# A change to a kernel

A Trainium2 kernel in raw Bass. Each change is traced through the code before it is run; then its result is given, and at the end why.

## The inputs

From the reference program:

~~~python
kernel_name = 'mk_seq_postln_d1_jaxref_r8_3d908b'
~~~

The reference program's inputs, by name, type and shape:

~~~text
L0_attn_x: float32 [4, 1024, 128]
L0_attn_ln_w: float32 [128]
L0_attn_ln_b: float32 [128]
L0_attn_W_in: float32 [128, 512]
L0_attn_conv_w: float32 [256, 1, 4]
L0_attn_conv_b: float32 [256]
L0_attn_W_xproj: float32 [256, 136]
L0_attn_W_dt: float32 [8, 256]
L0_attn_b_dt: float32 [256]
L0_attn_A_log: float32 [256, 64]
L0_attn_D: float32 [256]
L0_attn_W_out: float32 [256, 128]
L0_ffn_router_w: float32 [4, 128, 4]
L0_ffn_router_b: float32 [4, 4]
L0_ffn_ln_g: float32 [4, 4, 128]
L0_ffn_ln_b: float32 [4, 4, 128]
L0_ffn_w1: float32 [4, 4, 128, 512]
L0_ffn_b1: float32 [4, 4, 512]
L0_ffn_w2: float32 [4, 4, 512, 128]
L0_ffn_b2: float32 [4, 4, 128]
~~~

## The kernel

This version passes the check below. Parts that the changes do not touch are left out, as marked.

~~~python
from contextlib import ExitStack
import numpy as np
import concourse.bass as bass
from concourse import mybir
B, L, H = 4, 1024, 128
DI, N, R, KC = 256, 64, 8, 4
NL, E, F = 4, 4, 512
P = 128
HALVES = DI // P
BP = B // 2
TC = 64
NC = L // TC
NCH = BP * NC
DB = 128
NBLK = DI // DB
QD = 16
NQ = DB // QD
GD = 64
QPG = GD // QD
GI = 8
OCT = 8
NOCT = TC // OCT
SEG = TC + 1
# ... lines 24 to 34 left out
NT = NCH
EPS = 1e-5
GT = 4
NG = NT // GT
def build(nc, x, vecs, chan, taps, a_log, ident, w_in, w_xproj, w_dt, w_out,
# ... lines 40 to 51 left out
    x1_d = nc.dram_tensor("x1_d", (NCH, P, H), fp32).ap()
# ... lines 53 to 55 left out
    with ctx:
        def sb(name, shape, dt=fp32):
            return ctx.enter_context(nc.sbuf_tensor(name, shape, dt))
        def sem(name):
            return ctx.enter_context(nc.semaphore(name))
        PS = ctx.enter_context(nc.psum_tensor("PS", [P, 8, 512], fp32))
        ident_s = sb("ident_s", [P, P])
# ... lines 63 to 65 left out
        wout_s = sb("wout_s", [P, HALVES, H])
        rb_s = sb("rb_s", [P, NL * E])
        g_s = sb("g_s", [P, NL * E])
        lb_s = sb("lb_s", [P, NL * E])
        carry = sb("carry", [P, BP, DI])
        diag_s = sb("diag_s", [P, HALVES, P])
        neg_half = sb("neg_half", [P, 4])
        euler = sb("euler", [P, 1])
        ARENA = 39504
# ... lines 75 to 81 left out
        at_, space, limit = [0], [arena], [ARENA]
# ... lines 83 to 94 left out
        def take(*shape):
            return shaped(carve(int(np.prod(shape))), shape)
        def take_bf16(*shape):
            return shaped(carve(int(np.prod(shape)) // 2).bitcast(bf16), shape)
        HB = DB * SEG
        RD, RU = GI * (DB // GI) * TC // 2, TC * DB // 2
        at_[0] = 0
        hb, rhs_d, rhs_u = [], [], []
        for _ in range(NBLK):
            hb.append(take(HB))
            rhs_d.append(take_bf16(DB // GI, GI, TC))
# ... lines 106 to 113 stand in the diff
        ysb = take(DI)
        X1C_AT = at_[0]
        x1c = take(H)
        st_m = take(1, 6)
        mv_m = take(1, 2)
        rs_m = take(1)
# ... lines 120 to 122 left out
        at_[0] = 0
        dB = take(2, GD * SEG)
        dA = take(2, QD * SEG)
        at_[0] = 0
# ... lines 127 to 133 left out
        at_[0] = GD * SEG
# ... lines 135 to 138 left out
        dd, rest, slip, lg, sz_s, part, b_part = ([None, None] for _ in range(7))
        at_[0] = 0
# ... lines 141 to 149 left out
        at_[0] = HB
# ... lines 151 to 154 left out
        at_[0] = HB + RD
# ... lines 156 to 159 left out
        at_[0] = LOWER
        part[1] = [take_bf16(2, 2 * TT) for _ in range(PARTS)]
# ... lines 162 to 165 left out
        at_[0] = LOWER + HB
# ... lines 167 to 169 left out
        at_[0] = LOWER + HB + RD
# ... lines 171 to 173 left out
        assert at_[0] <= 2 * LOWER
        at_[0] = FRONT_END
        part[0] = [take_bf16(2, 2 * TT) for _ in range(PARTS)]
        b_part[0] = [take_bf16(4, 2, N) for _ in range(PARTS)]
        mag = [rest[bb][:, 0].rearrange("p (h t) -> p h t", t=TT) for bb in range(2)]
# ... lines 179 to 201 stand in the diff
        sm = take(GT)
        pr = take(GT, E)
        rank = take(GT, E)
        order = take(GT, E, E)
        selp = take(GT, E)
        comb = take(2, GT * E)
        csum = take(2, GT)
# ... lines 209 to 220 stand in the diff
        p_var = sem("p_var")
        p_rs = sem("p_rs")
        p_eps = sem("p_eps")
        f_var = sem("f_var")
        f_rs = sem("f_rs")
# ... lines 226 to 277 left out
        arg_ready = sem("arg_ready")
        dbp = sem("dbp")
        exp_done = sem("exp_done")
        evac_done = sem("evac_done")
        scan_done = sem("scan_done")
        slot_ready = sem("slot_ready")
        carried = sem("carried")
        y_done = sem("y_done")
        evacuated = sem("evacuated")
        c_spread = sem("c_spread")
# ... lines 288 to 293 stand in the diff
        out_ready = sem("out_ready")
        p_link = sem("p_link")
        post_done = sem("post_done")
        f_g = sem("f_g")
        f_bp = sem("f_bp")
        f_bias = sem("f_bias")
        f_xhT = sem("f_xhT")
        f_xhTs = sem("f_xhTs")
        f_lg = sem("f_lg")
        f_link = sem("f_link")
        f_moments = sem("f_moments")
# ... lines 305 to 307 left out
        f_y = sem("f_y")
# ... lines 309 to 311 left out
        rw_in = sem("rw_in")
        b1_in = sem("b1_in")
        b2_in = sem("b2_in")
        f_weighted = sem("f_weighted")
        f_last = sem("f_last")
        f_xhu = sem("f_xhu")
        f_upper = sem("f_upper")
        f_wp = sem("f_wp")
        f_xn = sem("f_xn")
# ... lines 321 to 324 left out
        f_sum = sem("f_sum")
        f_fin = sem("f_fin")
        f_fl = sem("f_fl")
        f_w = [sem(f"f_w{i}") for i in range(2)]
# ... lines 329 to 334 stand in the diff
        DL_LOADS = 16 * GI
        DU_LOADS = 16 * (OCT + 1)
        F_LOADS = 16 * (E + 1)
        FS0, FY0 = NG * E, 2 * NG * E
        P_LINKS = 2
        HIDDEN = (0, 1, 6)
        WEIGHTS = 16 * 11
        Q_EVACUATE, Q_TURN, Q_GATE, Q_PROJECT, Q_SUM, Q_STATS, Q_AGGREGATE, Q_NORM, Q_STORE, Q_CARRY = \
# ... lines 343 to 357 left out
        def apart(eng):
            eng.sem_inc(passed, 1)
        def tokens(v, c, pair):
            return v[pair * 2:pair * 2 + 2, bass.ds(c * TC, TC), :].rearrange("b t h -> t b h")
        def by_token(v):
            return v.rearrange("p b t -> p t b")
        def by_step(v):
            return v.rearrange("p (t b) -> p t b", b=2)
# ... lines 366 to 371 left out
        def run_blocks(eng, emit):
            for b in range(BP * NBLK):
                emit(0, b // NBLK, b % NBLK, False)
            with eng.Fori(1, NC - 1) as c:
                for b in range(BP * NBLK):
# ... lines 377 to 382 stand in the diff
        def _(sp):
            def load_x(k):
                it, bb = k // 2, k % 2
# ... lines 386 to 413 left out
            def load_products(c, pair, kk):
                it, o = pair * 2 + c // CPT, c % CPT * NOCT
                sp.dma_start(Bst[kk][0:ROWS], b_d[it].rearrange("(o e) b p n -> (e b p) o n", e=OCT)
                             [:, bass.ds(o, NOCT), :]).then_inc(du_in[kk], 16)
# ... lines 418 to 421 left out
            def load_args(c, pair, kk):
                it, t = pair * 2 + c // CPT, c % CPT * TC
                src = dl_d[it].rearrange("b p (k g i) t -> k i (b p) g t", k=NBLK, i=GI)
                for i in range(GI):
                    sp.dma_start(rhs_d[kk][RW * i:RW * i + RW, :, i, :], src[kk, i, :, :, bass.ds(t, TC)]
                                 ).then_inc(dl_in[kk], 16)
# ... lines 428 to 440 stand in the diff
                    load_x(k + 3)
                sp.wait_ge(a_sz, k + 1)
                sp.wait_ge(a_u, k + 1)
# ... lines 444 to 478 left out
            def emit(c, pair, kk, last):
                blk = c * BP * NBLK + pair * NBLK + kk
                chunk = c * BP + pair
                if held(blk) and not last:
                    nc_, np_, nk = (c, pair, 1) if kk == 0 else (c, 1, 0) if pair == 0 else (c + 1, 0, 0)
                    sp.wait_ge(dbp, 2 * QPG * blk)
                    apart(sp)
                    load_products(nc_, np_, nk)
                    sp.wait_ge(arg_ready, NQ * blk)
                    apart(sp)
                    load_args(nc_, np_, nk)
                if kk == 1 and not last:
# ... lines 491 to 522 stand in the diff
                    sp.wait_ge(f_fin, g + 1 + FIN0)
                    apart(sp)
                    for s in range(GT):
                        sp.dma_start(tokens(out, g * 2 + s // 2, s % 2), xo[:, gp, s, :]
                                     ).then_inc(f_out[gp], 16)
            sp.wait_ge(f_out[0], 8 * NT + 64)
            sp.wait_ge(f_out[1], 8 * NT + 64)
        @block.gpsimd
        def _(pool):
# ... lines 532 to 534 left out
            nc.gpsimd.memset(carry[:], 0.0).then_inc(zeroed, 1)
# ... lines 536 to 538 left out
            def rsqrt(rs, asked, answered, count):
                pool.wait_ge(asked, count)
                nc.gpsimd.tensor_tensor(rs, rs, neg_half[:, 0:rs.shape[-1]], ALU.pow).then_inc(answered, 1)
                pool.wait_ge(answered, count)
                apart(pool)
            def chunk_rsqrt(m):
                pool.wait_ge(p_var, m + 1)
                apart(pool)
                nc.gpsimd.tensor_scalar(rs_m, mv_m[:, :, 1], EPS, None, ALU.add).then_inc(p_eps, 1)
                pool.wait_ge(p_eps, m + 1)
                nc.gpsimd.tensor_tensor(rs_m, rs_m, neg_half[:, 0:1], ALU.pow).then_inc(p_rs, 1)
# ... lines 550 to 555 left out
            pool.sem_inc(f_y, FY0)
# ... lines 557 to 578 left out
            for k in range(ITEMS):
# ... lines 580 to 597 left out
                nc.gpsimd.tensor_tensor(b_part[bb][2][:, :, bb, :], b_rest[bb], b_part[bb][1][:, :, bb, :],
                                        ALU.subtract).then_inc(a_blo, 1)
            def slots(group, c, pair, kk, G_):
                blk = c * BP * NBLK + pair * NBLK + kk
                if held(group - 1):
                    pool.wait_ge(scan_done, QPG * (group - 1))
                if held(blk - 3):
                    pool.wait_ge(carried, blk - 3)
                apart(pool)
                d = kk * DB + G_ * GD
                nc.gpsimd.tensor_copy(seg(dB[:, G_])[:, :, 0], carry[:, pair, d:d + GD]).then_inc(slot_ready, 1)
            def spread_c(c, pair):
                chunk = c * BP + pair
                pool.wait_ge(slot_ready, 4 * chunk + 2)
                pool.wait_ge(c_in, 16 * (chunk + 1))
                if held(chunk - 1):
                    pool.wait_ge(y_done, 2 * chunk - 2)
                apart(pool)
                for b in range(2):
                    dst = cd[64 * b:64 * b + 64, pair, :, b:512:34]
                    src = c_in_s[64 * b:64 * b + 64].rearrange("p (g i) -> p g i", i=16)
                    nc.gpsimd.tensor_copy(dst, src).then_inc(c_spread, 1)
                pool.wait_ge(c_spread, 2 * chunk + 2)
                apart(pool)
            def emit(c, pair, kk, last):
                blk = c * BP * NBLK + pair * NBLK + kk
# ... lines 624 to 645 left out
            run_blocks(pool, emit)
            def prepare(l, pair, lp):
                pool.wait_ge(f_w[lp], F_LOADS * (pair + 1))
# ... lines 649 to 661 stand in the diff
                                        ).then_inc(f_rt, 1)
            def stage_scores(n, g, l):
                pool.wait_ge(f_sum, E * n + E)
                pool.wait_ge(f_lm, n + LG0)
                nc.gpsimd.tensor_tensor(scored, X[:, bass.ds(g * GT, GT), :].unsqueeze(2).broadcast_to([P, GT, E, H]),
                                        rw_s[:, bass.ds(l, 1)].broadcast_to([P, GT, E, H]), ALU.mult
                                        ).then_inc(f_scored, 1)
            def stage_bias(n, l, gp):
                pool.wait_ge(f_cw, n + 1)
                pool.wait_ge(f_yb, n + 1)
                nc.gpsimd.tensor_tensor(weighted, b2_s[:, bass.ds(l, 1)].broadcast_to([P, GT, E, H]),
# ... lines 673 to 687 stand in the diff
                    rsqrt(rs_f, f_var, f_rs, n + 3)
                    stage_scores(n + 1, 0 if new else g + 1, new[0] if new else layer[0])
                if new:
                    prepare(*new)
# ... lines 692 to 699 left out
        def _(act):
            act.wait_ge(weights, WEIGHTS)
            nc.scalar.activation(al, al, ACT.Exp).then_inc(a_start, 1)
            def take_xnT(k):
                bb = k % 2
                act.wait_ge(a_tp, k + 1)
                if k > 1:
                    act.wait_ge(a_zp, k - 1)
                    if k // 2 % 2:
                        nc.scalar.activation(xnT[bb][:, 0:KC - 1], xnT[bb][:, TT:], ACT.Identity).then_inc(a_halo, 1)
# ... lines 710 to 712 left out
                nc.scalar.activation(xnT[bb][:, KC - 1:], PS[:, 4 * bb, :], ACT.Identity, bias=vecs_s[:, 1:2],
                                     scale=vecs_s[:, 0:1]).then_inc(a_xnT, 1)
# ... lines 715 to 720 left out
            def first_part_du(k):
                bb = k % 2
                act.wait_ge(a_dut, k + 1)
                nc.scalar.activation(part[bb][0][:, 1, :], PS[:, 4 * bb + 2:4 * bb + 4, :].rearrange("p k d -> p (k d)"),
                                     ACT.Identity).then_inc(a_p0, 1)
            def second_part(k):
                act.wait_ge(a_rest, k + 1)
                nc.scalar.activation(part[k % 2][1], rest[k % 2], ACT.Identity).then_inc(a_p1, 1)
            for k in range(2):
                take_xnT(k)
            for k in range(ITEMS):
# ... lines 732 to 735 left out
                act.wait_ge(a_xip, HALVES * (k + 1))
# ... lines 737 to 756 left out
                nc.scalar.activation(mag[bb], mag[bb], ACT.Exp, scale=-1.0).then_inc(a_mag, 1)
# ... lines 758 to 764 left out
            def exponent(s, half):
                if held(s - 1):
                    act.wait_ge(scan_done, s - 1)
                act.wait_ge(arg_ready, s + 1)
# ... lines 769 to 771 left out
            def take_products(group, G_, r):
                if r == 0 and held(group - 1):
                    act.wait_ge(scan_done, QPG * (group - 1))
                act.wait_ge(dbp, group * QPG + r + 1)
                nc.scalar.activation(seg(dB[:, G_])[:, :, 1 + 2 * OCT * r:1 + 2 * OCT * (r + 1)],
                                     PS[:, 2:4, :].rearrange("p o (t d) -> p d (o t)", d=GD), ACT.Identity
                                     ).then_inc(evac_done, 1)
            def evacuate(c, pair, kk):
                blk, chunk = c * BP * NBLK + pair * NBLK + kk, c * BP + pair
                act.wait_ge(y_done, blk + 1)
                if kk == 0 and held(chunk):
                    act.wait_ge(post_t, chunk)
                nc.scalar.activation(ysb[:, kk * DB:(kk + 1) * DB], PS[:, 4 + kk, 0:DB], ACT.Identity
                                     ).then_inc(evacuated, 1)
            def carry_state(c, pair, kk):
                act.wait_ge(scan_done, NQ * (c * BP * NBLK + pair * NBLK + kk + 1))
                nc.scalar.activation(carry[:, pair, kk * DB:(kk + 1) * DB], seg(hb[kk])[:, :, TC], ACT.Identity
                                     ).then_inc(carried, 1)
            def store_x1(m):
                act.wait_ge(post_done, m + 1)
                act.dma_start(x1_d[m], x1c).then_inc(x1_out, 16)
            def emit(c, pair, kk, last):
                blk, chunk = c * BP * NBLK + pair * NBLK + kk, c * BP + pair
                for q in range(NQ):
# ... lines 796 to 798 left out
                    if q == 0 and not held(blk):
                        second_part(LAST)
                        act.wait_ge(a_blo, ITEMS)
                    if not (last and G_ == 1):
# ... lines 803 to 812 stand in the diff
            for r in range(QPG):
                take_products(0, 0, r)
            first_part_delta(LAST)
# ... lines 816 to 826 stand in the diff
                if isinstance(g, int) and g == 0:
                    act.wait_ge(f_bias, l + 1)
                for e in range(E):
                    act.wait_ge(f_y, FY0 + E * n + e - 1)
# ... lines 831 to 837 left out
        def _(pe):
# ... lines 839 to 917 left out
            def arguments(c, pair, kk, q):
                s = (c * BP * NBLK + pair * NBLK + kk) * NQ + q
                if q == 0:
                    pe.wait_ge(dl_in[kk], DL_LOADS * (c * BP + pair + 1))
# ... lines 922 to 927 left out
                last.then_inc(arg_ready, 1)
            def products(c, pair, kk, G_, r):
                n = ((c * BP * NBLK + pair * NBLK + kk) * 2 + G_) * QPG + r
                if G_ == 0 and r == 0:
                    pe.wait_ge(du_in[kk], DU_LOADS * (c * BP + pair + 1))
                if held(n):
                    pe.wait_ge(evac_done, n)
# ... lines 935 to 938 left out
                last.then_inc(dbp, 1)
            def sum_states(c, pair, kk, part):
                blk, chunk = c * BP * NBLK + pair * NBLK + kk, c * BP + pair
                if part == 0:
                    pe.wait_ge(scan_done, NQ * (blk + 1))
                    if held(blk - 1):
                        pe.wait_ge(evacuated, blk - 1)
                    if kk == 0:
                        pe.wait_ge(c_spread, 2 * chunk + 2)
                for step in range(part * TC // NQ, (part + 1) * TC // NQ):
                    i, j = step // 4, step % 4
                    last = nc.tensor.matmul(PS[32 * j:32 * j + 32, 4 + kk, 0:DB], cd[:, pair, j, 32 * i:32 * i + 32],
                                            seg(hb[kk])[:, :, 1 + 16 * j + i],
                                            start=(i == 0), stop=(i == 15), tile_position=(0, 32 * j))
# ... lines 953 to 971 stand in the diff
                chunk = c * BP + pair
                for q in range(NQ):
                    G_, r = q // QPG, q % QPG
# ... lines 975 to 980 left out
                    elif not last:
                        arguments(*following(c, pair, kk), q + 2 - NQ)
                    if q == Q_TURN and kk == 1 and held(chunk):
# ... lines 984 to 989 stand in the diff
            turn_du(LAST)
            arguments(0, 0, 0, 1)
            pe.wait_ge(diag_done, HALVES)
# ... lines 993 to 1002 stand in the diff
                    last = nc.tensor.transpose(PS[:, 5, s * P:(s + 1) * P], xhs[:, gp, s], ident_s[:])
                last.then_inc(f_xhT, 1)
            def bias_of_offset(l, pair, lp):
# ... lines 1006 to 1012 stand in the diff
            def first(n, lp, gp, e):
                for c in range(GT):
                    i = E * GT * n + GT * e + c
# ... lines 1016 to 1022 left out
            def second(n, lp, e):
                pe.wait_ge(f_gelu, E * GT * n + GT * e + GT + 3)
                pe.wait_ge(f_sum, FS0 + E * n + e - 1)
# ... lines 1026 to 1036 stand in the diff
                n = l * NG + g
                if isinstance(g, int) and g == 0:
# ... lines 1039 to 1044 stand in the diff
                second(n, lp, 0)
                if more:
                    stage_xh(n + 1, 1 - gp)
                first(n, lp, gp, 2)
# ... lines 1049 to 1054 left out
        def _(dve):
            def moments(link, links, src, st, mv, rs, tiles, asked):
                for s in range(tiles):
                    last = nc.vector.bn_stats(st[:, s, :], src(s))
                last.then_inc(link, 1)
                dve.wait_ge(link, links + 1)
                apart(dve)
                for s in range(tiles):
                    last = nc.vector.bn_aggr(mv[:, s, :], st[:, s, :])
                last.then_inc(link, 1)
                dve.wait_ge(link, links + 2)
                nc.vector.tensor_scalar(rs, mv[:, :, 1], EPS, None, ALU.add).then_inc(asked, 1)
            def scaled(src, mv, rs, dst, tiles):
                for s in range(tiles):
                    last = nc.vector.tensor_scalar(dst(s), src(s), mv[:, s, 0:1], rs[:, s:s + 1],
                                                   ALU.subtract, ALU.mult)
                return last
# ... lines 1072 to 1075 left out
            def input_norm(k):
# ... lines 1077 to 1080 left out
                scaled(lambda s: xt[bb][:, s], mv_a[:, bb], rs_a[:, bb], lambda s: xn[bb][:, s], 4).then_inc(a_xn, 1)
            def steps(k):
# ... lines 1083 to 1085 left out
                nc.vector.tensor_tensor(lg[bb], lg[bb], slip[bb], ALU.subtract).then_inc(a_exact, 1)
                dve.wait_ge(a_exact, k + 1)
                dve.wait_ge(a_rl, k + 1)
                nc.vector.tensor_tensor(dd[bb][:, 0], lg[bb], rl[bb], ALU.add).then_inc(a_delta, 1)
                dve.wait_ge(a_delta, k + 1)
                nc.vector.tensor_tensor(dd[bb][:, 1], dd[bb][:, 0], u_s[bb], ALU.mult).then_inc(a_du, 1)
# ... lines 1092 to 1107 left out
            nc.vector.tensor_scalar(al, al, -1.0, None, ALU.mult).then_inc(a_parts, 1)
            dve.wait_ge(a_parts, 1)
            for w in range(PARTS - 1):
                nc.vector.tensor_copy(a_part[w], al).then_inc(a_parts, 1)
                dve.wait_ge(a_parts, 2 * w + 2)
                nc.vector.tensor_tensor(al if w == 0 else a_part[2], al, a_part[w], ALU.subtract).then_inc(a_parts, 1)
# ... lines 1114 to 1118 left out
            for k in range(ITEMS):
# ... lines 1120 to 1136 left out
                nc.vector.tensor_copy(bc_t[bb][0:N], PS[0:N, 4 * bb, :]).then_inc(a_bc, 1)
                dve.wait_ge(a_mag, 2 * k + 2)
                nc.vector.tensor_scalar(one_p[bb], mag[bb], 1.0, None, ALU.add).then_inc(a_onep, 1)
# ... lines 1140 to 1146 left out
                nc.vector.tensor_copy(b_part[bb][0][:, :, bb, :], by_tile(PS[:, 4 * bb + 1, 0:4 * N])).then_inc(a_bhi, 1)
                dve.wait_ge(a_bhi, k + 1)
                nc.vector.tensor_tensor(b_rest[bb], by_tile(PS[:, 4 * bb + 1, 0:4 * N]), b_part[bb][0][:, :, bb, :],
                                        ALU.subtract).then_inc(a_brest, 1)
                if k > 0:
                    dve.wait_ge(a_p1, k)
                    nc.vector.tensor_tensor(part[1 - bb][2], rest[1 - bb], part[1 - bb][1], ALU.subtract
                                            ).then_inc(a_p2, 1)
            steps(LAST)
            dve.wait_ge(a_p2, LAST)
# ... lines 1157 to 1172 stand in the diff
                nc.vector.bn_aggr(mv_m[:, 0, :], st_m[:, 0, :]).then_inc(p_var, 1)
            def chunk_norm(m):
# ... lines 1175 to 1181 stand in the diff
                    G_ = q // QPG
                    if q % QPG == 0:
                        dve.wait_ge(evac_done, QPG * (2 * blk + G_ + 1))
                        dve.wait_ge(slot_ready, 2 * blk + G_ + 1)
# ... lines 1186 to 1192 stand in the diff
                    lo = (q % QPG) * QD * SEG
                    nc.vector.tensor_tensor_scan(hb[kk][:, q * QD * SEG:(q + 1) * QD * SEG], dA[:, q % 2],
                                                 dB[:, G_, lo:lo + QD * SEG], 0.0, ALU.mult, ALU.add
# ... lines 1196 to 1198 left out
                    if kk == 0 and held(chunk - 1):
# ... lines 1200 to 1203 left out
                        if q == Q_AGGREGATE:
                            chunk_aggregate(chunk - 2)
                    if q == Q_NORM and kk == 1 and held(chunk - 1):
                        chunk_norm(chunk - 2)
# ... lines 1208 to 1240 stand in the diff
            def scaled_apart(src, mv, rs, dst, tiles):
                for s in range(tiles):
                    last = nc.vector.scalar_tensor_tensor(dst(s), src(s), mv[:, s, 0:1],
# ... lines 1244 to 1254 stand in the diff
                return v.unsqueeze(2).broadcast_to([P, GT, E])
            def stage_scores(n, l):
                dve.wait_ge(f_scored, n + 1)
                dve.wait_ge(f_rt, n + LG0)
                nc.vector.reduce_sum(lgt, scored, AX.X).then_inc(f_lm, 1)
                dve.wait_ge(f_lm, n + 1 + LG0)
                nc.vector.tensor_tensor(lgt, lgt, rb_s[:, bass.ds(l * E, E)].unsqueeze(1).broadcast_to([P, GT, E]),
                                        ALU.add).then_inc(f_link, 1)
                dve.wait_ge(f_link, n * F_LINKS + 1)
                nc.vector.reduce_max(mx, lgt, AX.X).then_inc(f_link, 1)
                dve.wait_ge(f_link, n * F_LINKS + 2)
                nc.vector.tensor_tensor(lgt, lgt, each(mx), ALU.subtract).then_inc(f_lg, 1)
            def stage_router(n, gp):
                dve.wait_ge(f_rt, n + 1 + LG0)
                nc.vector.reduce_sum(sm, ex, AX.X).then_inc(f_link, 1)
# ... lines 1270 to 1272 left out
                nc.vector.tensor_tensor(pr, ex, each(sm), ALU.mult).then_inc(f_link, 1)
# ... lines 1274 to 1284 left out
                nc.vector.reduce_sum(rank, order.rearrange("p s j e -> p s e j"), AX.X).then_inc(f_link, 1)
                dve.wait_ge(f_link, n * F_LINKS + 7)
                nc.vector.scalar_tensor_tensor(selp, rank, 2.0, pr, ALU.is_lt, ALU.mult).then_inc(f_link, 1)
                dve.wait_ge(f_link, n * F_LINKS + 8)
                nc.vector.reduce_sum(sm, selp, AX.X).then_inc(f_link, 1)
# ... lines 1290 to 1293 left out
                nc.vector.tensor_tensor(cw, selp, each(sm), ALU.mult).then_inc(f_cw, 1)
                dve.wait_ge(f_cw, n + 1)
                nc.vector.reduce_sum(csum[:, gp], cw, AX.X).then_inc(f_cs, 1)
            def sum_bias(n):
# ... lines 1298 to 1302 left out
                nc.vector.tensor_tensor(bias2, weighted[:, :, 0], weighted[:, :, 1], ALU.add).then_inc(f_yb, 1)
# ... lines 1304 to 1310 left out
            def add_expert(n, g, gp, e):
                dve.wait_ge(f_y, FY0 + E * n + e + 1)
                dve.wait_ge(f_x0, n + 2)
                dve.wait_ge(f_sum, FS0 + E * n + e)
                for s in range(GT):
                    last = nc.vector.scalar_tensor_tensor(at(X, g, s), PS[:, 2 + e % 2, s * P:(s + 1) * P],
                                                          comb[:, gp, s * E + e:s * E + e + 1], at(X, g, s),
                                                          ALU.mult, ALU.add)
                last.then_inc(f_sum, 1)
            def split_xh(n, gp):
                dve.wait_ge(f_xhT, n + 1 + XH0)
# ... lines 1322 to 1331 stand in the diff
                dve.wait_ge(x_in, 32)
                dve.wait_ge(f_sum, FS0 + E * (NG * (NL - 1) + g + 1))
                dve.wait_ge(f_fin, g + FIN0)
                tiles = lambda v: v[:, bass.ds(g * GT, GT), :]
                nc.vector.tensor_tensor(xsum_o, tiles(X), tiles(X1), ALU.add).then_inc(f_fl, 1)
                dve.wait_ge(f_fl, g * O_LINKS + 1)
                dve.wait_ge(f_out[gp], 64 * (g // 2) + 64)
                moments(f_fl, g * O_LINKS + 1, lambda s: xsum_o[:, s], st_o, mv_o, rs_o, GT, o_var)
                dve.wait_ge(o_rs, g + 1)
                scaled_apart(lambda s: xsum_o[:, s], mv_o, rs_o, lambda s: xo[:, gp, s], GT).then_inc(f_fin, 1)
# ... lines 1342 to 1353 stand in the diff
                n = l * NG + g
                next_l, _, next_lp = new or layer
                if new:
                    add_bias(next_l, next_lp)
# ... lines 1358 to 1415 left out
~~~

## The check

Each version is built for the chip and then run in the instruction-level simulator with its race detector on. The run must end, and the outputs must be finite and agree with the reference within bounds. A version can fail by a data race, a semaphore race, a deadlock, NaN or inf, wrong values, a read of memory that it has not written, or a refusal by the build. The simulator fills memory that was never written with NaN and refuses most reads of bytes that still belong to an earlier tile.

## Change 1, to the kernel above

~~~diff
--- before.py
+++ after.py
@@ -106,8 +106,11 @@
             rhs_u.append(take_bf16(NOCT, OCT, DB))
         LOWER = HB + RD + RU
         assert at_[0] == 2 * LOWER
+        BST_AT = at_[0]
         Bst = [take_bf16(NOCT, 2 * N) for _ in range(NBLK)]
+        C_IN_AT = at_[0]
         c_in_s = take(TC)
+        USZ_AT = at_[0]
         usz = take(2, HALVES, 2, TC)
         xres = take(H)
         G = take(HALVES, P)
@@ -179,23 +182,29 @@
         one_p = [rest[bb][:, 1].rearrange("p (h t) -> p h t", t=TT) for bb in range(2)]
         space[0], limit[0] = arena, ARENA
         at_[0] = 0
-        w1_s = take(2, E, F)
+        w1_s, w2_s = [None, None], [None, None]
+        X = take(NT, H)
+        w1_s[1] = take(E, F)
+        w2_s[1] = take(E * GT, H)
+        bias1 = take(2, E * GT)
+        assert at_[0] <= HB
+        at_[0] = HB
+        w1_s[0] = take(E, F)
+        w2_s[0] = take(E * GT, H)
+        assert at_[0] == HB + RD
         w1g = take(E, F)
+        rw_s = take(NL, E, H)
+        assert at_[0] == LOWER
         w1p = parts_w1[:].rearrange("p (l w e f) -> p l w e f", l=2, w=2, e=E)
         xhT = parts_xh[:].rearrange("p (g w t) -> p g w t", g=2, w=2)
-        w2_s = take(2, E * GT, H)
-        bias1 = take(2, E * GT)
-        rw_s = take(NL, E, H)
-        X = take(NT, H)
-        b1_s = take(NL * E * GT)
-        assert at_[0] <= LOWER
         X1 = take(NT, H)
-        scored = take(GT, E, H)
         b2_s = take(NL, E, H)
         weighted = take(GT, E, H)
+        assert at_[0] <= LOWER + HB
+        at_[0] = LOWER + HB
+        scored = take(GT, E, H)
+        xhs = take(2, GT, P)
         bias2 = take(GT, H)
-        xhs = take(2, GT, P)
-        hT = take(2, GT, 512)
         lgt = take(GT, E)
         mx = take(GT)
         ex = take(GT, E)
@@ -209,12 +218,21 @@
         st_f = take(GT, 6)
         mv_f = take(GT, 2)
         rs_f = take(GT)
-        xo = take(2, GT, H)
-        xsum_o = take(GT, H)
         st_o = take(GT, 6)
         mv_o = take(GT, 2)
         rs_o = take(GT)
-        assert at_[0] <= X1C_AT
+        hT = take(2, GT, 512)
+        assert at_[0] <= BST_AT
+        at_[0] = BST_AT
+        xo = take(2, GT, H)
+        assert at_[0] <= C_IN_AT
+        at_[0] = C_IN_AT
+        b1_s = take(NL * E * GT)
+        at_[0] = USZ_AT
+        xsum_o = take(GT, H)
+        at_[0] = BST_AT
+        usz_last = take(2, HALVES, 2, TC)
+        xres_last = carry[:, 0, 0:H]
         passed = sem("passed")
         a_var = sem("a_var")
         a_rs = sem("a_rs")
@@ -288,6 +306,8 @@
         x1_out = sem("x1_out")
         x_in = sem("x_in")
         post_in = sem("post_in")
+        post_last = sem("post_last")
+        x_first = sem("x_first")
         post_t = sem("post_t")
         diag_done = sem("diag_done")
         g_done = sem("g_done")
@@ -329,6 +349,7 @@
         f_out = [sem(f"f_out{i}") for i in range(2)]
         FIN0, LG0, XH0 = 1, 1, 1
         NB = NCH * NBLK
+        CARRIED = NB - BP * NBLK
         A_STORES = 32
         ROW_STORES = 16 * PAIRS * 3
         LAST = ITEMS - 1
@@ -377,6 +398,19 @@
                     emit(c, b // NBLK, b % NBLK, False)
             for b in range(BP * NBLK):
                 emit(NC - 1, b // NBLK, b % NBLK, b == BP * NBLK - 1)
+        def usz_of(m):
+            return usz_last if isinstance(m, int) and m == NCH - 1 else usz
+        def xres_of(m):
+            return xres_last if isinstance(m, int) and m == NCH - 1 else xres
+        def await_post(eng, m):
+            if isinstance(m, int) and m == NCH - 1:
+                eng.wait_ge(post_last, 80)
+            else:
+                eng.wait_ge(post_in, 80 * m + 80)
+        def turned(m, h):
+            return PS[:, 7, P + h * P:2 * P + h * P] if isinstance(m, int) and m == NCH - 1 else PS[:, 6, h * P:(h + 1) * P]
+        def projected(m):
+            return PS[:, 7, 3 * P:] if isinstance(m, int) and m == NCH - 1 else PS[:, 7, 0:P]
         def held(count):
             return not isinstance(count, int) or count > 0
         @block.sync
@@ -428,13 +462,19 @@
             def load_c(c, pair):
                 it, t = pair * 2 + c // CPT, c % CPT * TC
                 sp.dma_start(c_in_s, c_d[it].rearrange("b n t -> (b n) t")[:, bass.ds(t, TC)]).then_inc(c_in, 16)
-            def load_post(c, pair):
+            def load_post(c, pair, usz, xres, landed):
                 it, t = pair * 2 + c // CPT, c % CPT * TC
                 for i, dram in enumerate((u_d, sz_d)):
                     for h in range(HALVES):
                         sp.dma_start(usz[:, i, h, :, :], dram[it, :, h * P:(h + 1) * P, bass.ds(t, TC)]
-                                     .rearrange("b p t -> p b t")).then_inc(post_in, 16)
-                sp.dma_start(xres, tokens(x, c, pair)).then_inc(post_in, 16)
+                                     .rearrange("b p t -> p b t")).then_inc(landed, 16)
+                sp.dma_start(xres, tokens(x, c, pair)).then_inc(landed, 16)
+            def load_weights(l):
+                lp = l % 2
+                sp.dma_start(w1_s[lp], w1[l].rearrange("e h f -> h e f")).then_inc(f_w[lp], 16)
+                for e in range(E):
+                    sp.dma_start(w2_s[lp][:, e * GT:(e + 1) * GT], w2[l, e].rearrange("(c p) h -> p c h", p=P)
+                                 ).then_inc(f_w[lp], 16)
             for k in range(ITEMS):
                 it, bb = k // 2, k % 2
                 if 1 <= k < ITEMS - 3:
@@ -491,32 +531,36 @@
                     sp.wait_ge(c_spread, 2 * chunk + 2)
                     apart(sp)
                     load_c(c if pair == 0 else c + 1, 1 - pair)
+                if last:
+                    sp.wait_ge(arg_ready, NQ * blk)
+                    load_weights(0)
+                    sp.wait_ge(dbp, 2 * QPG * blk)
+                    sp.dma_start(rw_s, router_w.rearrange("p (l e h) -> p l e h", l=NL, e=E)).then_inc(rw_in, 16)
+                    sp.wait_ge(c_spread, 2 * NCH)
+                    sp.dma_start(b1_s, b1).then_inc(b1_in, 16)
+                    sp.wait_ge(slot_ready, 2 * blk - 2)
+                    load_post(c, pair, usz_last, xres_last, post_last)
                 if kk == 1 and held(chunk):
                     if held(chunk - 1):
                         sp.wait_ge(post_done, chunk - 1)
                     apart(sp)
-                    load_post(c if pair else c - 1, 1 - pair)
+                    load_post(c if pair else c - 1, 1 - pair, usz, xres, post_in)
             run_blocks(sp, emit)
-            sp.wait_ge(post_done, NCH - 1)
-            load_post(NC - 1, BP - 1)
             sp.wait_ge(y_done, NB - 1)
-            sp.wait_ge(carried, NB - 1)
+            sp.wait_ge(carried, CARRIED)
             sp.wait_ge(x1_out, 16 * (NCH - 2))
             stored = lambda lo, hi: x1_d[lo:hi].rearrange("m p h -> p m h")
-            sp.dma_start(X[:, 0:NCH - 2], stored(0, NCH - 2)).then_inc(x_in, 16)
-            sp.dma_start(b1_s, b1).then_inc(b1_in, 16)
-            sp.dma_start(rw_s, router_w.rearrange("p (l e h) -> p l e h", l=NL, e=E)).then_inc(rw_in, 16)
-            with sp.Fori(0, NL // 2) as l2:
-                for lp in range(2):
-                    l = l2 * 2 + lp
-                    sp.wait_ge(f_y, NG * E * (l + 1))
-                    sp.dma_start(w1_s[:, lp],
-                                 w1[l].rearrange("e h f -> h e f")).then_inc(f_w[lp], 16)
-                    for e in range(E):
-                        sp.dma_start(w2_s[:, lp, e * GT:(e + 1) * GT], w2[l, e].rearrange("(c p) h -> p c h", p=P)
-                                     ).then_inc(f_w[lp], 16)
+            sp.dma_start(X[:, 0:GT], stored(0, GT)).then_inc(x_first, 16)
+            sp.dma_start(X[:, GT:NCH - 2], stored(GT, NCH - 2)).then_inc(x_in, 16)
+            for m in range(NCH - 2, NCH):
+                sp.wait_ge(post_done, m + 1)
+                sp.dma_start(x1_d[m], x1c).then_inc(x1_out, 16)
+            load_weights(1)
             sp.wait_ge(x1_out, 16 * NCH)
             sp.dma_start(X1, stored(0, NCH)).then_inc(x_in, 16)
+            for l in range(2, NL):
+                sp.wait_ge(f_y, NG * E * (l + 1))
+                load_weights(l)
             with sp.Fori(0, NG // 2) as g2:
                 for gp in range(2):
                     g = g2 * 2 + gp
@@ -649,13 +693,9 @@
                 if not isinstance(l, int) or l > 0:
                     pool.wait_ge(f_wp, E * l)
                 for e in range(E):
-                    nc.gpsimd.tensor_tensor(w1g[:, e], w1_s[:, lp, e],
+                    nc.gpsimd.tensor_tensor(w1g[:, e], w1_s[lp][:, e],
                                             g_s[:, bass.ds(l * E + e, 1)].broadcast_to([P, F]), ALU.mult
                                             ).then_inc(f_g, 1)
-            chunk_rsqrt(NCH - 2)
-            pool.wait_ge(y_done, NB - 1)
-            prepare(0, 0, 0)
-            chunk_rsqrt(NCH - 1)
             def stage_exp(n):
                 pool.wait_ge(f_lg, n + 1 + LG0)
                 nc.gpsimd.tensor_tensor(ex, euler[:].unsqueeze(2).broadcast_to([P, GT, E]), lgt, ALU.pow
@@ -673,15 +713,19 @@
                                         comb[:, gp].rearrange("p (s e) -> p s e", e=E).unsqueeze(3).broadcast_to(
                                             [P, GT, E, H]), ALU.mult).then_inc(f_weighted, 1)
             def begin(first_layer):
-                pool.wait_ge(f_last, 2)
-                pool.wait_ge(x_in, 16)
+                rsqrt(rs_f, f_var, f_rs, 1)
+                chunk_rsqrt(NCH - 2)
+                pool.wait_ge(arg_ready, NQ * NB)
+                pool.wait_ge(x_first, 16)
                 pool.wait_ge(rw_in, 16)
-                rsqrt(rs_f, f_var, f_rs, 1)
+                stage_scores(0, 0, 0)
+                chunk_rsqrt(NCH - 1)
                 rsqrt(rs_f, f_var, f_rs, 2)
-                stage_scores(0, 0, 0)
                 stage_exp(0)
+                pool.wait_ge(y_done, NB)
                 pool.wait_ge(b2_in, 16)
                 stage_bias(0, 0, 0)
+                pool.wait_ge(x_in, 16)
             def step(layer, g, gp, new, more):
                 n = layer[0] * NG + g
                 if more:
@@ -803,10 +847,15 @@
                         take_products(2 * blk + G_ + 1, 1 - G_, r)
                     if q == Q_EVACUATE and held(chunk):
                         evacuate(c if pair else c - 1, 1 - pair, kk)
-                    if q == Q_CARRY and held(blk):
+                    if q == Q_CARRY and held(blk) and not (isinstance(c, int) and c == NC - 1 and pair + kk):
                         carry_state(*((c, pair, 0) if kk else (c, 0, 1) if pair else (c - 1, 1, 1)))
                     if q == Q_STORE and kk == 1 and held(chunk - 1):
                         store_x1(chunk - 2)
+                if last:
+                    act.wait_ge(f_w[0], F_LOADS)
+                    for e in range(E):
+                        nc.scalar.activation(w1g[:, e], w1_s[0][:, e], ACT.Identity, scale=g_s[:, e:e + 1]
+                                             ).then_inc(f_g, 1)
             exponent(0, 0)
             act.wait_ge(c_stored[0], 16 * NIT)
             act.wait_ge(c_stored[1], 16 * NIT)
@@ -816,11 +865,8 @@
             first_part_du(LAST)
             run_blocks(act, emit)
             evacuate(NC - 1, BP - 1, 0)
-            store_x1(NCH - 2)
             evacuate(NC - 1, BP - 1, 1)
-            act.wait_ge(carried, NB - 1)
             act.dma_start(b2_s, b2.rearrange("p (l e h) -> p l e h", l=NL, e=E)).then_inc(b2_in, 16)
-            store_x1(NCH - 1)
             def step(layer, g, gp, new, more):
                 l, pair, lp = layer
                 n = l * NG + g
@@ -953,19 +999,30 @@
                 if part == NQ - 1:
                     last.then_inc(y_done, 1)
             def turn(m):
-                pe.wait_ge(post_in, 80 * m + 80)
+                await_post(pe, m)
                 pe.wait_ge(evacuated, (m + 1) * NBLK)
                 for h in range(HALVES):
-                    nc.tensor.matmul(PS[:, 6, h * P:(h + 1) * P].rearrange("p (t b) -> p b t", b=2), diag_s[:, h],
-                                     usz[:, 0, h], start=True, stop=False)
-                    last = nc.tensor.matmul(PS[:, 6, h * P:(h + 1) * P], ysb[:, h * P:(h + 1) * P], ident_s[:],
+                    t = turned(m, h)
+                    nc.tensor.matmul(t.rearrange("p (t b) -> p b t", b=2), diag_s[:, h],
+                                     usz_of(m)[:, 0, h], start=True, stop=False)
+                    last = nc.tensor.matmul(t, ysb[:, h * P:(h + 1) * P], ident_s[:],
                                             start=False, stop=True)
                 last.then_inc(post_t, 1)
             def project(m):
                 pe.wait_ge(g_done, m + 1)
                 for h in range(HALVES):
-                    last = nc.tensor.matmul(PS[:, 7, 0:P], G[:, h], wout_s[:, h], start=(h == 0), stop=(h == 1))
+                    last = nc.tensor.matmul(projected(m), G[:, h], wout_s[:, h], start=(h == 0), stop=(h == 1))
                 last.then_inc(out_ready, 1)
+            def bias_of_first(e):
+                if e == 0:
+                    pe.wait_ge(f_w[0], F_LOADS)
+                    pe.wait_ge(evac_done, 2 * QPG * NB)
+                for c in range(GT):
+                    ec = e * GT + c
+                    last = nc.tensor.matmul(PS[:, 3, ec:ec + 1], w1_s[0][:, e, c * P:(c + 1) * P],
+                                            lb_s[:, e:e + 1], start=True, stop=True)
+                if e == E - 1:
+                    last.then_inc(f_bp, 1)
             def following(c, pair, kk):
                 return (c, pair, 1) if kk == 0 else (c, 1, 0) if pair == 0 else (c + 1, 0, 0)
             def emit(c, pair, kk, last):
@@ -984,6 +1041,8 @@
                         turn(chunk - 1)
                     if q == Q_PROJECT and kk == 0 and held(chunk - 1):
                         project(chunk - 2)
+                    if last and q >= NQ - E:
+                        bias_of_first(q - NQ + E)
             arguments(0, 0, 0, 0)
             for r in range(QPG):
                 products(0, 0, 0, 0, r)
@@ -993,10 +1052,8 @@
             run_blocks(pe, emit)
             for part in range(NQ):
                 sum_states(NC - 1, BP - 1, 1, part)
-                if part == Q_PROJECT:
+                if part == 1:
                     project(NCH - 2)
-            turn(NCH - 1)
-            project(NCH - 1)
             def stage_xh(n, gp):
                 pe.wait_ge(f_xn, n + 1)
                 for s in range(GT):
@@ -1006,7 +1063,7 @@
                 pe.wait_ge(f_w[lp], F_LOADS * (pair + 1))
                 for ec in range(E * GT):
                     e, c = ec // GT, ec % GT
-                    last = nc.tensor.matmul(PS[:, 4, ec:ec + 1], w1_s[:, lp, e, c * P:(c + 1) * P],
+                    last = nc.tensor.matmul(PS[:, 4, ec:ec + 1], w1_s[lp][:, e, c * P:(c + 1) * P],
                                             lb_s[:, bass.ds(l * E + e, 1)], start=True, stop=True)
                 last.then_inc(f_bp, 1)
                 pe.wait_ge(f_bias, l + 1)
@@ -1026,11 +1083,13 @@
                 for s in range(GT):
                     for c in range(GT):
                         last = nc.tensor.matmul(PS[:, 2 + e % 2, s * P:(s + 1) * P], hT[:, e % 2, c, s * P:(s + 1) * P],
-                                                w2_s[:, lp, e * GT + c], start=(c == 0), stop=(c == GT - 1))
+                                                w2_s[lp][:, e * GT + c], start=(c == 0), stop=(c == GT - 1))
                 last.then_inc(f_y, 1)
             def begin(first_layer):
-                bias_of_offset(*first_layer)
                 stage_xh(0, 0)
+                pe.wait_ge(p_link, (NCH - 2) * P_LINKS + 1)
+                turn(NCH - 1)
+                pe.wait_ge(f_bias, 1)
                 pe.wait_ge(f_xhTs, 1)
             def step(layer, g, gp, new, more):
                 l, pair, lp = layer
@@ -1039,6 +1098,8 @@
                     pe.wait_ge(f_wp, l * E + E)
                 pe.wait_ge(f_xhTs, n + 1)
                 first(n, lp, gp, 0)
+                if isinstance(n, int) and n == 0:
+                    project(NCH - 1)
                 if new:
                     bias_of_offset(*new)
                 first(n, lp, gp, 1)
@@ -1157,16 +1218,17 @@
             def gate(m):
                 dve.wait_ge(post_t, m + 1)
                 for h in range(HALVES):
-                    last = nc.vector.tensor_tensor(by_step(G[:, h]), by_step(PS[:, 6, h * P:(h + 1) * P]),
-                                                   by_token(usz[:, 1, h]), ALU.mult)
+                    last = nc.vector.tensor_tensor(by_step(G[:, h]), by_step(turned(m, h)),
+                                                   by_token(usz_of(m)[:, 1, h]), ALU.mult)
                 last.then_inc(g_done, 1)
             def add_residual(m):
-                dve.wait_ge(post_in, 80 * m + 80)
+                await_post(dve, m)
                 dve.wait_ge(out_ready, m + 1)
-                nc.vector.scalar_tensor_tensor(xres, xres, 2.0, PS[:, 7, 0:H], ALU.mult, ALU.add).then_inc(p_link, 1)
+                nc.vector.scalar_tensor_tensor(xres_of(m), xres_of(m), 2.0, projected(m), ALU.mult, ALU.add
+                                               ).then_inc(p_link, 1)
             def chunk_stats(m):
                 dve.wait_ge(p_link, m * P_LINKS + 1)
-                nc.vector.bn_stats(st_m[:, 0, :], xres).then_inc(p_link, 1)
+                nc.vector.bn_stats(st_m[:, 0, :], xres_of(m)).then_inc(p_link, 1)
             def chunk_aggregate(m):
                 dve.wait_ge(p_link, m * P_LINKS + 2)
                 apart(dve)
@@ -1175,7 +1237,7 @@
                 if held(m):
                     dve.wait_ge(x1_out, 16 * m)
                 dve.wait_ge(p_rs, m + 1)
-                scaled(lambda s: xres, mv_m, rs_m, lambda s: x1c, 1).then_inc(post_done, 1)
+                scaled(lambda s: xres_of(m), mv_m, rs_m, lambda s: x1c, 1).then_inc(post_done, 1)
             def emit(c, pair, kk, last):
                 blk, chunk = c * BP * NBLK + pair * NBLK + kk, c * BP + pair
                 for q in range(NQ):
@@ -1186,7 +1248,7 @@
                     dve.wait_ge(exp_done, blk * NQ + q + 1)
                     if q == 0 and held(blk - 1):
                         dve.wait_ge(y_done, blk - 1)
-                        dve.wait_ge(carried, blk - 1)
+                        dve.wait_ge(carried, min(blk - 1, CARRIED) if isinstance(blk, int) else blk - 1)
                     if q == 0 and kk == 1 and not held(chunk):
                         dve.wait_ge(a_rows[1], ROW_STORES * NIT)
                         dve.wait_ge(a_p2, ITEMS)
@@ -1208,33 +1270,26 @@
                     if q == Q_GATE and kk == 1 and held(chunk):
                         gate(chunk - 1)
             run_blocks(dve, emit)
-            def split_w1(l, lp):
+            def upper_w1(l, lp):
                 for e in range(E):
                     dve.wait_ge(f_g, E * l + e + 1)
                     nc.vector.tensor_copy(w1p[:, lp, 0, e], w1g[:, e]).then_inc(f_upper, 1)
+            def lower_w1(l, lp):
                 for e in range(E):
                     dve.wait_ge(f_upper, E * l + e + 1)
                     nc.vector.tensor_tensor(w1p[:, lp, 1, e], w1g[:, e], w1p[:, lp, 0, e].bitcast(fp32), ALU.subtract
                                             ).then_inc(f_wp, 1)
+            def split_w1(l, lp):
+                upper_w1(l, lp)
+                lower_w1(l, lp)
             dve.wait_ge(scan_done, NB * NQ)
-            for m in range(NCH - 2, NCH):
-                if m == NCH - 1:
-                    split_w1(0, 0)
-                    gate(m)
-                add_residual(m)
-                chunk_stats(m)
-                chunk_aggregate(m)
-                chunk_norm(m)
+            dve.wait_ge(arg_ready, NQ * NB)
+            nc.vector.memset(order, 0.0).then_inc(f_sum, FS0)
+            dve.wait_ge(f_sum, FS0)
+            def keep(m):
                 dve.wait_ge(y_done, NB - 1)
                 dve.wait_ge(post_done, m + 1)
                 nc.vector.tensor_copy(X[:, m], x1c).then_inc(f_last, 1)
-            dve.wait_ge(carried, NB - 1)
-            dve.wait_ge(post_done, NCH)
-            dve.wait_ge(f_w[0], F_LOADS)
-            nc.vector.memset(order, 0.0).then_inc(f_sum, FS0)
-            dve.wait_ge(f_sum, FS0)
-            dve.wait_ge(x_in, 16)
-            dve.wait_ge(f_last, 2)
             F_LINKS = 10
             def at(v, g, s):
                 return v[:, bass.ds(g * GT + s, 1), :].rearrange("p a h -> p (a h)")
@@ -1244,11 +1299,15 @@
                                                           rs[:, s:s + 1].broadcast_to([P, H]),
                                                           ALU.subtract, ALU.mult)
                 return last
+            def stage_moments(n, g):
+                dve.wait_ge(f_sum, E * n + E)
+                moments(f_moments, n * 2, lambda s: at(X, g, s), st_f, mv_f, rs_f, GT, f_var)
             def stage_norm(n, g, gp):
-                dve.wait_ge(f_sum, E * n + E)
+                stage_moments(n, g)
+                stage_scale(n, g, gp)
+            def stage_scale(n, g, gp):
                 if held(n):
                     dve.wait_ge(f_xhT, n - 1 + XH0)
-                moments(f_moments, n * 2, lambda s: at(X, g, s), st_f, mv_f, rs_f, GT, f_var)
                 dve.wait_ge(f_rs, n + 1)
                 scaled_apart(lambda s: at(X, g, s), mv_f, rs_f, lambda s: xhs[:, gp, s], GT).then_inc(f_xn, 1)
             def each(v):
@@ -1322,10 +1381,10 @@
                 nc.vector.tensor_copy(xhT[:, gp, 0], PS[:, 5, :]).then_inc(f_xhu, 1)
                 dve.wait_ge(f_xhu, n + 1)
                 nc.vector.tensor_tensor(xhT[:, gp, 1], PS[:, 5, :], xhT[:, gp, 0].bitcast(fp32), ALU.subtract).then_inc(f_xhTs, 1)
-            def add_bias(l, lp):
+            def add_bias(l, lp, first=False):
                 dve.wait_ge(b1_in, 16)
                 dve.wait_ge(f_bp, l + 1)
-                nc.vector.tensor_tensor(bias1[:, lp], PS[:, 4, 0:E * GT], b1_s[:, bass.ds(l * E * GT, E * GT)],
+                nc.vector.tensor_tensor(bias1[:, lp], PS[:, 3 if first else 4, 0:E * GT], b1_s[:, bass.ds(l * E * GT, E * GT)],
                                         ALU.add).then_inc(f_bias, 1)
             O_LINKS = 3
             def finish(g, gp):
@@ -1342,12 +1401,30 @@
             def last_layer(l):
                 return isinstance(l, int) and l == NL - 1
             def begin(first_layer):
-                add_bias(0, 0)
-                stage_norm(0, 0, 0)
-                stage_norm(1, 1, 1)
+                upper_w1(0, 0)
+                dve.wait_ge(y_done, NB - 1)
+                add_bias(0, 0, True)
+                dve.wait_ge(x_first, 16)
+                stage_moments(0, 0)
+                lower_w1(0, 0)
+                stage_scale(0, 0, 0)
+                add_residual(NCH - 2)
+                chunk_stats(NCH - 2)
+                chunk_aggregate(NCH - 2)
                 split_xh(0, 0)
+                gate(NCH - 1)
+                chunk_norm(NCH - 2)
+                keep(NCH - 2)
                 stage_scores(0, 0)
+                add_residual(NCH - 1)
+                chunk_stats(NCH - 1)
+                chunk_aggregate(NCH - 1)
+                dve.wait_ge(x_in, 16)
+                stage_moments(1, 1)
+                stage_scale(1, 1, 1)
                 stage_router(0, 0)
+                chunk_norm(NCH - 1)
+                keep(NCH - 1)
                 sum_bias(0)
             def step(layer, g, gp, new, more):
                 l, pair, lp = layer
~~~

### Trace

1. The diff, in order.
- Layout: `X`, `w1_s[1]`, `w2_s[1]`, `bias1` go in hb[0]; `w1_s[0]`, `w2_s[0]` in rhs_d[0]; `w1g`, `rw_s` in rhs_u[0]; `X1`, `b2_s`, `weighted` in hb[1]; `scored`, `xhs`, small tiles and `hT` in rhs_d[1]/rhs_u[1]; `xo`, `usz_last` on Bst; `b1_s` on c_in_s; `xsum_o` on usz; `xres_last` on carry.
- Semaphores `post_last`, `x_first`; constant `CARRIED`; helpers `turned` and `projected` put chunk 31 in bank 7.
- SP: an early `load_weights(0)`, `rw_s`, `b1_s` and last-post load; a split X load; the stores of chunks 30 and 31.
- Pool: `begin` reordered, `prepare(0,0,0)` dropped.
- ACT: `carry_state` skipped near the end, `w1g` scaled for layer 0, two `store_x1` calls dropped.
- PE: `bias_of_first` in bank 3; `turn(31)` and `project(31)` moved into `begin` and `step`.
- DVE: `begin` interleaves the tail chunks with layer 0; `keep`, `stage_moments`, `stage_scale` are new.

2. Space. HB = 128*65 = 8320 words, RD = RU = 4096, LOWER = 16512, BST_AT = 33024. Region 0: 4096+2048+2048+32 = 8224 <= 8320. From 8320: 2048+2048 ends at 12416 = HB+RD; `w1g` and `rw_s` end at 16512 = LOWER. `X1`, `b2_s`, `weighted` end at 24704 <= 24832. From 24832, `scored`, `xhs`, `bias2` end at 28416; `hT` takes 4096, leaving 512 words below 33024 for the small tiles. The printed ones need about 270; the few unprinted cannot be summed, but the margin is comfortable. `xo` is 1024 words, exactly the two Bst tiles; `b1_s` 64 equals c_in_s; `xsum_o` 512 equals usz. The asserts hold.

3. Do SP's early loads overwrite live operands? In block 63, `sp.wait_ge(arg_ready, NQ * blk)` is 504, so the arguments of blocks 0..62 are finished and rhs_d[0] is free. `dbp` 504 frees rhs_u[0] and Bst[0]. `c_spread` 64 is chunk 31's spread, freeing c_in_s. `slot_ready` 2*63-2 = 124 covers groups 0..123; pair 0, kk 0 was last read by groups 120 and 121, so `xres_last` is free of readers. Its last writer is `carry_state` of block 56, and the slots of block 60 wait `carried` 57. Closed.

4. Does the lower carry count hang a waiter? With c = 15 only pair 0, kk 0 carries, and it carries block 59, so the total is 60 = CARRIED. DVE waits min(blk-1, 60); the pool's highest wait is 63-3 = 60. No waiter exceeds the count.

5. Can the early SP waits starve the load of chunk 30's post data? It is behind `c_spread` 64, which needs `slot_ready` 126, `c_in` 512 and `y_done` 60. None needs chunk 30's `turn`. It proceeds.

6. Is the x1c and x_in bookkeeping sound? ACT stores chunks 0..29, giving 480; SP waits 480, then stores 30 and 31; `chunk_norm(31)` waits 496. The second `x_in` load is issued after `x1_out` 512, hence after `post_done` 32, and DVE passed `x_in` 16 before `chunk_norm(31)`. So the wait for 16 cannot be met by the X1 increments.

7. `w1g` on ACT: by block 63, G_=0, ACT has waited `dbp` up to 512, so rhs_u[0] has no reader left; `f_w[0]` 80 supplies w1_s[0]. The Trainium skill's ScalarE page states that scale may be a [128,1] operand, so `scale=g_s[:, e:e + 1]` is legal. `f_g` rises by 4 as before.

8. `bias_of_first` in bank 3: `evac_done` 512 puts it after the last product evacuation, whose products are all needed by DVE's second half of block 63. Does PE's wait at q = 4 stop its own producers? ACT's last `take_products` is at q = 3 and needs arguments already issued. DVE reads bank 3 on `f_bp` 1; PE `begin` waits `f_bias` 1 before `second` can write bank 3. Closed.

9. Bank 7 for chunk 31: `pe.wait_ge(p_link, (NCH - 2) * P_LINKS + 1)` is 61, the increment of `add_residual(30)`, so its PSUM read is over when `turn(31)` writes. `project(31)` waits `g_done` 32, after `gate(31)` has read. Closed.

10. Bank 5. PE's tail runs `sum_states(NC - 1, BP - 1, 1, part)`, writing `PS[..., 4 + kk, 0:DB]`, which is bank 5, and raises `y_done` to 64. ACT then runs `evacuate(NC - 1, BP - 1, 1)`: it waits `y_done` 64 and reads `PS[:, 5, 0:DB]`, raising `evacuated` to 64. PE's next work used to be `turn(NCH - 1)`, which contains `pe.wait_ge(evacuated, (m + 1) * NBLK)` = 64. That call left the tail. `begin` now opens with `stage_xh(0, 0)`, which waits only `f_xn` 1 and transposes into `PS[:, 5, s * P:(s + 1) * P]` for s = 0..3, covering the columns ACT reads. The wait of 64 comes afterwards, inside `turn(31)`. Does `f_xn` 1 imply the evacuation?

11. Follow `f_xn` 1 backwards. `stage_scale(0, 0, 0)` needs `f_rs` 1, from the pool's first `begin` instruction after `f_var` 1. DVE before it waits `f_g` 4, `y_done` 63, `b1_in`, `f_bp` 1 and `x_first`. The `f_g` increments are issued by ACT in the last `emit`, before both tail evacuations. `f_bp` is PE's own, inside block 63. `x_first` comes from SP after `y_done` 63, `carried` 60, `x1_out` 480. None reaches `evacuated` 64, or even `y_done` 64. PE's own wait in `sum_states` of block 63 is `evacuated` 62, covering blocks up to 61. So the read of bank 5 by ACT and its overwrite by PE are unordered. The Trainium skill's PSUM page also treats TensorE writing while ScalarE reads one bank and quadrant as a collision, so the hazard is more than overwritten data.

12. Remaining places: bank 4's next writer, `bias_of_offset`, follows `turn(31)` and so evacuation 64; banks 0, 1 and 6 are free through `scan_done` 512 and `g_done` 31. X1's load follows `turn(31)` too. The DVE and pool `begin` sequences interlock without a cycle: scores follow `chunk_rsqrt(30)`, and `project(31)` follows `gate(31)`.

13. Weighing: deadlock, space and semaphore counts close on the printed lines. The one fault is step 11, bank 5 between ACT's last evacuation and PE's first normalized transpose, absent of order on every schedule. The forecast is that the race detector reports it.

Verdict before the run: it fails with a data race (chance of passing: 8 in 100).

### Result

The version failed with a data race.

~~~text
PsumBankConflict: PSUM bank conflict (core 0): PE WRITE(PS) and the earlier Activation READ(PS) both use PSUM bank 5, partitions 0-31, and nothing orders them: the earlier instruction is Activation instruction #1285 and engine PE is only synchronized with Activation instructions through #1283.
Prior Instruction I-2945 : ACT Activation wait:S[y_done]>=64 out=[dt.float32@arena_set+35136:[[39504, 128], [1, 128]]] in=[dt.float32@PS_set+2560:[[4096, 128], [1, 128]], 0, 1, 0] func=ActivationFunctionType.Identity  update:S[evacuated]++1
Current Instruction I-5983 :  PE Matmult wait:S[f_xn]>=1 out=[dt.float32@PS_set+2560:[[4096, 128], [1, 128]]] in=[dt.float32@ident_s_set:[[128, 128], [1, 128]], dt.float32@arena_set+26880:[[39504, 128], [1, 128]]] start_tensor_calc=True stop_tensor_calc=True is_transpose=True tile_size=(128, 128) tile_position=(0, 0) 
~~~

## Trying a fix

Steps 10 and 11 found this fault. Activation #1285 is the `y_done` 64 evacuation of bank 5; PE's `f_xn` 1 transpose is synchronized only through #1283. PE needs `evacuated` to reach `NB`, 64, before `stage_xh(0, 0)`; the wait inside the following `turn(NCH - 1)` is too late.

~~~diff
--- before.py
+++ after.py
@@ -1087,4 +1087,5 @@
                 last.then_inc(f_y, 1)
             def begin(first_layer):
+                pe.wait_ge(evacuated, NB)
                 stage_xh(0, 0)
                 pe.wait_ge(p_link, (NCH - 2) * P_LINKS + 1)
~~~

`evacuated` 64 comes from the very read that collided, so all four transposes into bank 5 follow it. The wait adds no cycle: ACT's last two evacuations need only `post_t` 31 and `y_done` 63 and 64, all raised by PE before `begin`. No count or space total changes. Bank 4 and bank 7 are ordered by the printed waits; the remaining risk is a second fault in left-out lines, hidden until now. Chance of passing: 84 in 100.

The patched version passed the check.

The run confirms that ordering PE's first transposes behind ACT's last evacuation removes the conflict, and that no further fault shows in the simulator; the patched version was not run on a chip. The patch cures the fault. It gives up only the overlap of those transposes with that evacuation, which bank 5 could not allow; no other printed place needs mending. The forecast's "need only" is too narrow: ACT's queue also passes `act.wait_ge(f_w[0], F_LOADS)` first; PE passes the same wait in `bias_of_first(0)`, before `begin`, so it adds no cycle either.

## Why change 1 failed

The rule is that two engines may not use one PSUM bank and quadrant without an order between them. The Trainium skill's PSUM page says the hardware does not arbitrate TensorE writes against ScalarE reads there, so a chip could get wrong `ysb` or a collision error (not run). Before the change, the `turn` call in PE's tail supplied that order, ahead of `stage_xh(0, 0)`.

The trace in hindsight. The verdict was right. Steps 10 and 11 decided it, and their findings hold. Step 8's "needs arguments already issued" is loose: the printed wait in `take_products` is `dbp`, 127*4+3+1 = 512 at the last. Its "q = 3" and step 12's "banks 0, 1 and 6 are free" rest partly on left-out lines. Step 2's "few unprinted" small tiles do not exist: the lines from `lgt` to `rs_o` are all printed, and their shapes come to 264 words. The patched version differs only by the added wait, so its pass settles the doubts of steps 8 and 12 for the simulator.

To carry over. When a call is moved, list the waits inside it, and check every access that then comes ahead of them, in PSUM by bank and quadrant: here a transpose preceded the `evacuated` wait that had ordered bank 5.
